# A change to a kernel

A Trainium2 kernel in raw Bass. Each change is traced through the code before it is run; then its result is given, and at the end why.

## The inputs

The reference program's inputs, by name, type and shape:

~~~text
x: float32 [6250, 128]
src: int32 [200000]
dst: int32 [200000]
edge_type_2: int32 [200000]
edge_type_64: int32 [200000]
edge_weight: float32 [200000]
L0_gnn_W_self: float32 [128, 128]
L0_gnn_b_self: float32 [128]
L0_gnn_W_msg: float32 [128, 128]
L0_gnn_b_msg: float32 [128]
L0_gnn_rel_emb: float32 [64, 128]
L1_gnn_W0: float32 [128, 128]
L1_gnn_b0: float32 [128]
L1_gnn_W1: float32 [128, 128]
L1_gnn_b1: float32 [128]
L1_gnn_attention: float32 [2, 4, 32]
L1_gnn_scale: float32 [2, 4, 32]
L1_gnn_offset: float32 [2, 4, 32]
L2_gnn_W_data: float32 [128, 128]
L2_gnn_b_data: float32 [128]
L2_gnn_W_control: float32 [128, 128]
L2_gnn_b_control: float32 [128]
L2_gnn_W_self: float32 [128, 128]
L2_gnn_b_self: float32 [128]
L3_gnn_W: float32 [128, 128]
L3_gnn_b: float32 [128]
~~~

## The kernel

This version passes the check below. Parts that the changes do not touch are left out, as marked.

~~~python
import concourse.bass as bass
from concourse import mybir
from contextlib import ExitStack
P = 128
ALU = mybir.AluOpType
ACT = mybir.ActivationFunctionType
AX = mybir.AxisListType
F32 = mybir.dt.float32
F32R = mybir.dt.float32r
BF16 = mybir.dt.bfloat16
I32 = mybir.dt.int32
U32 = mybir.dt.uint32
U8 = mybir.dt.uint8
RMAX = bass.bass_isa.ReduceOp.max
QUAD = 4
GROUP = 16
# ... lines 17 to 24 left out
def gnn_four_layers_kernel(nc, t, out):
    N, D = t["x"].shape
    E = t["src"].shape[0]
    REL = t["L0_gnn_rel_emb"].shape[0]
    RSHIFT = 19
    RECIP = -(-(1 << RSHIFT) // (-(-N // P)))
    NT = -(-N // P)
# ... lines 32 to 43 left out
    with ExitStack() as ctx:
        def sb(name, shape, dt, c=ctx):
            return c.enter_context(nc.sbuf_tensor(name, shape, dt))
        def sem(name, c=ctx):
            return c.enter_context(nc.semaphore(name))
        def ps(name, shape, c, dt=F32):
            return c.enter_context(nc.psum_tensor(name, shape, dt))
# ... lines 51 to 56 left out
        def equal(v, o, pairs, n, w, at=0):
# ... lines 58 to 64 left out
        def by_sixteens(rows):
            whole = rows // 16 * 16
            return [(0, whole)] + ([(whole, rows)] if rows > whole else [])
        def apart(eng):
            eng.sem_inc(passed, 1)
        iota_f = sb("iota_f", [P, P], F32)
        iota_b = sb("iota_b", [P, 2 * P], BF16)
        ident_f = sb("ident_f", [P, P], F32)
# ... lines 73 to 78 left out
        B = sb("B", [P, NT, P], F32)
        terms_at = nc.sbuf_base
        SUMS_BYTES = -(-NT * XW * 4 // 32) * 32
        ROW = 2 * P + 2
        terms = sb("terms", [P, (SUMS_BYTES + NT * ROW * 4) // 2], BF16)
        X = terms[:, 0:NT * 3 * P].rearrange("p (t s d) -> p t s d", s=3, d=P)
# ... lines 85 to 88 left out
        with ExitStack() as c1:
# ... lines 90 to 92 left out
            earlier = sb("earlier", [P, QUAD, P], F32, c1)
            before = earlier[:, QUAD - 1, :]
            after = sb("after", [P, P], F32, c1)
# ... lines 96 to 99 left out
            own = sb("own", [P, COLS], F32, c1)
            bucket = sb("bucket", [NT, NT], F32, c1)
            key = sb("key", [P, COLS + GROUP], F32, c1)
            rec = early[:, 0:(COLS + GROUP) * REC // 2].bitcast(F32).rearrange("p (c w) -> p c w", w=REC // 4)
            null = sb("null", [P, 8 * GROUP, REC // 4], F32, c1)
            run = sb("run", [NT, 2, 2, NT], F32, c1)
# ... lines 106 to 109 left out
            loads = sem("loads", c1)
            ends = sem("ends", c1)
            pads = sem("pads", c1)
            consts = sem("consts", c1)
# ... lines 114 to 119 stand in the diff
            pdst = sb("pdst", [P, COLS], I32, c0)
            esrc = sb("esrc", [P, COLS], I32, c0)
            edst = sb("edst", [P, COLS], I32, c0)
            ety2 = sb("ety2", [P, COLS], I32, c0)
            ety64 = sb("ety64", [P, COLS], I32, c0)
            ew = sb("ew", [P, COLS], F32, c0)
            with nc.Block() as block:
                full = E // COLS
                rest = E - full * COLS
                def load_edges(eng, tl, name, done):
                    for a, b in by_sixteens(full):
                        eng.dma_start(tl[a:b, :], t[name][a * COLS:b * COLS].rearrange("(p c) -> p c", c=COLS)).then_inc(done, 16)
                    if rest:
                        eng.dma_start(tl[full:full + 1, 0:rest], t[name][full * COLS:E].rearrange("(p c) -> p c", p=1)).then_inc(done, 16)
                LOAD = 16 * (len(by_sixteens(full)) + (1 if rest else 0))
                @block.scalar
                def _(act):
                    act.wait_ge(pads, 5)
                    for tl, name in ((ety2, "edge_type_2"), (ety64, "edge_type_64"), (ew, "edge_weight")):
                        load_edges(act, tl, name, loads)
                @block.sync
                def _(sp):
# ... lines 142 to 147 stand in the diff
                    step = 8 * GROUP
                    n = 0
                    for a in range(0, NREC, step):
# ... lines 151 to 156 stand in the diff
                            base=PAD, channel_multiplier=0).then_inc(pads, 1)
                    gp.iota(edst[:, :].rearrange("p (a b) -> p a b", a=PADS), pattern=[[1, PADS], [0, COLS // PADS]],
                            base=PAD, channel_multiplier=0).then_inc(pads, 1)
                    gp.iota(iota_f[:, :], pattern=[[1, P]], base=0, channel_multiplier=0,
                            allow_small_or_imprecise_dtypes=True).then_inc(consts, 1)
                    gp.iota(iota_b[:, :], pattern=[[1, 2 * P]], base=0, channel_multiplier=0,
                            allow_small_or_imprecise_dtypes=True).then_inc(consts, 1)
                    gp.iota(bucket[:, :], pattern=[[1, NT]], base=0, channel_multiplier=NT,
                            allow_small_or_imprecise_dtypes=True).then_inc(consts, 1)
                    for m, v in ((ident_f, 0.0), (ident_b, 0.0), (earlier.rearrange("p k n -> p (k n)"), 1.0), (after, 1.0)):
                        gp.memset(m[:, :], v).then_inc(pool_step, 1)
                    gp.memset(ones_f[:, :], 1.0).then_inc(consts, 1)
                    gp.memset(zero_b[:, :], 0.0).then_inc(consts, 1)
# ... lines 170 to 175 stand in the diff
                                         base=0, pattern=[[-1, P]], channel_multiplier=1).then_inc(consts, 1)
                    gp.affine_select(out=before, in_=before, compare_op=ALU.is_gt, fill=0.0,
                                     base=0, pattern=[[-1, P]], channel_multiplier=1).then_inc(consts, 1)
                    gp.affine_select(out=after[:, :], in_=after[:, :], compare_op=ALU.is_gt, fill=0.0,
                                     base=0, pattern=[[1, P]], channel_multiplier=-1).then_inc(consts, 1)
                @block.vector
                def _(v):
                    n = [0]
                    def link(ins):
                        n[0] += 1
                        ins.then_inc(prep, 1)
                        v.wait_ge(prep, n[0])
                    v.memset(ety2[:, :], 0).then_inc(pads, 1)
                    v.memset(ety64[:, :], 0).then_inc(pads, 1)
                    v.memset(ew[:, :], 0.0).then_inc(pads, 1)
                    link(v.memset(null[:, :, :], 0.0))
                    v.memset(null_h[:, :, H_DL:H_DL + 2], -1.0).then_inc(null_ok, 1)
                    v.memset(null_h[:, :, H_SL:H_SL + 2], -1.0).then_inc(null_ok, 1)
                    for a in (td_b, ts64_b, key):
                        link(v.memset(a[:, COLS:COLS + GROUP], 0.0))
                    for a in (ts_p, td_p):
                        link(v.memset(a[:, COLS:COLS + GROUP, :], 0.0))
                    link(v.memset(rec[:, COLS:COLS + GROUP, :], 0.0))
                    v.wait_ge(ends, 2 * LOAD)
                    def place_and_tile(p, e):
                        link(v.tensor_scalar(p[:, :], e[:, :], float(RECIP), None, ALU.mult))
                        link(v.tensor_scalar(p[:, :], p[:, :], RSHIFT, None, ALU.logical_shift_right))
                        link(v.scalar_tensor_tensor(out=e[:, :], in0=p[:, :], scalar=-float(NT), in1=e[:, :], op0=ALU.mult, op1=ALU.add))
                    place_and_tile(psrc, esrc)
                    link(v.tensor_copy(ts_p[:, 0:COLS, :], twice(esrc[:, :], COLS)))
                    place_and_tile(pdst, edst)
                    link(v.tensor_copy(td_p[:, 0:COLS, :], twice(edst[:, :], COLS)))
                    v.wait_ge(consts, 12)
            with ExitStack() as c2:
                pH = ps("pH", [NT, 512], c2)
                pB = ps("pB", [P, 512], c2)
# ... lines 212 to 215 left out
                incl = sb("incl", [NT, NT], F32, c2)
                hot = sem("hot", c2)
                filled = sem("filled", c2)
# ... lines 219 to 224 stand in the diff
                    def _(v):
                        def onehots(g_first, par):
                            cols = bass.ds(g_first, GROUP)
# ... lines 228 to 234 left out
                        v.tensor_scalar(rec_8[:, 0:COLS, B_REL], ety64[:, :], 0.0, float(REL - 1), ALU.max, ALU.min)
                        v.wait_ge(filled, 3)
                        v.tensor_tensor(key[:, 0:COLS], key[:, 0:COLS], edst[:, :], ALU.add)
                        v.scalar_tensor_tensor(out=own[:, :], in0=edst[:, :], scalar=float(P), in1=own[:, :], op0=ALU.mult, op1=ALU.add)
                        v.wait_ge(counted, 2 * HN + 3)
                        n = [0]
                        def link(ins):
                            n[0] += 1
                            ins.then_inc(ostep, 1)
                            v.wait_ge(ostep, n[0])
# ... lines 245 to 248 left out
                        link(v.tensor_tensor(cnt[:, :], incl[:, :], cnt[:, :], ALU.subtract))
                        link(v.tensor_tensor(cnt[:, :], cnt[:, :], bucket[:, :], ALU.subtract))
                        v.wait_ge(tri_done, 2)
                        link(v.tensor_scalar(cnt[:, :], cnt[:, :], pB[0:NT, 0:1], float(BUCKETS - 1), ALU.add, ALU.add))
                        link(v.tensor_scalar(run[:, :, 1, :], cnt[:, :].unsqueeze(1).broadcast_to([NT, 2, NT]),
                                             float(P), None, ALU.mult))
                        link(v.tensor_copy(n_over[:, :], pB[0:1, 8:9]))
                    @block.scalar
                    def _(act):
                        act.activation(key[:, 0:COLS], esrc[:, :], ACT.Copy, scale=64.0).then_inc(filled, 1)
                        act.activation(own[:, :], esrc[:, :], ACT.Copy, scale=float(NT * P)).then_inc(filled, 1)
                        act.activation(ts64_b[:, 0:COLS], esrc[:, :], ACT.Copy, scale=64.0).then_inc(filled, 1)
                        act.activation(td_b[:, 0:COLS], edst[:, :], ACT.Copy)
                        act.activation(rec_h[:, 0:COLS, H_SL:H_SL + 2], twice(psrc[:, :], COLS), ACT.Copy)
# ... lines 263 to 273 stand in the diff
                                for k in range(GROUP):
                                    mm = pe.matmul(pH[:, 0:NT], hts[:, par, k, 0:NT], htd[:, par, k, 0:NT], start=False, stop=False, skip_group_check=True)
                                mm.then_inc(counted, 1)
                        pe.matmul(pH[:, 0:NT], zero_b[:, 0:NT], zero_b[:, 0:NT], start=False, stop=True, skip_group_check=True).then_inc(counted, 1)
                        pe.wait_ge(ostep, 5)
                        pe.matmul(pB[0:NT, 0:1], after[0:NT, 0:NT], incl[:, NT - 1:NT], start=True, stop=True).then_inc(tri_done, 1)
                        pe.matmul(pB[0:1, 8:9], incl[:, NT - 1:NT], ones_f[0:NT, 0:1], start=True, stop=True).then_inc(tri_done, 1)
            c0.close()
            with ExitStack() as c2:
# ... lines 283 to 286 left out
                s_deg = sem("s_deg", c2)
                hT = sb("hT", [NT, 2, QUAD, P], F32, c2)
                junk = sb("junk", [P, 2, QUAD, QUAD * P], F32, c2)
# ... lines 290 to 297 left out
                pK = [ps(f"pK{i}", [P, 512], c2) for i in range(2)]
                pT = [ps(f"pT{i}", [P, 512], c2) for i in range(2)]
                pG = [ps(f"pG{i}", [P, 512], c2) for i in range(2)]
                pR = ps("pR", [P, 512], c2)
                DEPTH = 2
# ... lines 303 to 305 left out
                s_ht = sem("s_ht", c2)
                s_run = sem("s_run", c2)
                s_look = sem("s_look", c2)
                s_rank = sem("s_rank", c2)
                s_base = sem("s_base", c2)
# ... lines 311 to 336 stand in the diff
                        v.sem_inc(s_rank, DEPTH)
                        v.sem_inc(s_base, DEPTH)
                        def hot(g, par):
                            cols = bass.ds(g * GROUP, GROUP)
# ... lines 341 to 344 left out
                        def places(g, par, hf):
                            h = 2 * g + hf
                            mine = slice(hf * HALF, (hf + 1) * HALF)
                            cols = bass.ds(g * GROUP + hf * HALF, HALF)
                            v.wait_ge(s_base, (h + 1) * (HALF // QUAD) + 2)
                            v.tensor_reduce(base[:, mine, :], prod[:, mine, :, :], AX.X, ALU.add).then_inc(s_pos, 1)
# ... lines 351 to 353 left out
                            v.scalar_tensor_tensor(out=far[:, mine], in0=base[:, mine, 0], scalar=float(P), in1=base[:, mine, 1],
                                                   op0=ALU.is_ge, op1=ALU.mult).then_inc(s_pos, 1)
# ... lines 356 to 360 left out
                            v.tensor_scalar(posl[:, mine], pos[:, mine], P - 1, None, ALU.bitwise_and).then_inc(s_pos, 1)
                            v.tensor_scalar(posh[:, mine], pos[:, mine], 7, None, ALU.logical_shift_right).then_inc(s_pos, 1)
                            v.wait_ge(s_pos, h * 8 + 7)
# ... lines 364 to 369 stand in the diff
                                g = 2 * i + par
                                for w in range(GROUP // QUAD):
                                    q = g * (GROUP // QUAD) + w
                                    v.wait_ge(s_turned, q + 1)
                                    for k in range(QUAD):
                                        col = w * QUAD + k
# ... lines 376 to 381 stand in the diff
                                    if w % 2 == 1:
                                        places(g, par, w // 2)
                                    if w == 1:
                                        hot(g + 1, 1 - par)
                        v.wait_ge(s_deg, 1)
                        v.tensor_copy(dego[:, :], pR[0:NT, NTE:NTE + P]).then_inc(s_deg, 1)
                        v.wait_ge(s_deg, 3)
                        v.tensor_scalar(degs[:, :], pG[0][:, 0:NT], 1.0, None, ALU.add).then_inc(s_deg, 1)
                        v.wait_ge(s_deg, 5)
                        v.reciprocal(deg_out[:, :], degs[:, :]).then_inc(s_deg, 1)
                        n = [0]
                        def link(ins):
                            n[0] += 1
                            ins.then_inc(s_link, 1)
# ... lines 396 to 421 stand in the diff
                        pe.matmul(pR[0:NT, 0:2 * P], zero_b[:, 0:NT], iota_b[:, :], start=True, stop=False, skip_group_check=True)
                        def keys_and_turn(q, w, par, g):
                            pe.wait_ge(s_rank, q + 1)
                            for k in range(QUAD):
                                col = g * GROUP + w * QUAD + k
                                for part, st in ((ts64_b, True), (td_b, False)):
                                    pe.matmul(pK[w % 2][:, k * P:(k + 1) * P], part[:, bass.ds(col, 1)].broadcast_to([P, P]), ident_b[:, :], start=st, stop=not st)
                            pe.wait_ge(s_ht, q + 1)
# ... lines 430 to 435 stand in the diff
                            for par in range(2):
                                g = 2 * i + par
                                for w in range(GROUP // QUAD):
                                    q = g * (GROUP // QUAD) + w
                                    pe.wait_ge(s_run, q + 1)
                                    for k in range(QUAD):
                                        pe.matmul(pR[0:NT, 0:NTE + P], hts[:, par, w * QUAD + k, 0:NT], htd[:, par, w * QUAD + k, :], start=False, stop=False, skip_group_check=True)
                                    if w + 1 < GROUP // QUAD:
# ... lines 444 to 446 left out
                                        keys_and_turn(q + 1, 0, 1 - par, g + 1)
                                    pe.wait_ge(s_ht, q + 3)
                                    pe.wait_ge(s_base, q + 1)
# ... lines 450 to 490 stand in the diff
                                for w in range(GROUP // QUAD):
                                    q = g * (GROUP // QUAD) + w
                                    act.wait_ge(s_turned, q + 1)
# ... lines 494 to 525 stand in the diff
                            for k in range(g * HALF, (g + 1) * HALF):
                                gp.indirect_dma_start(rec_d, bass.IndirectOffsetOnAxis(ap=idx[:, k:k + 1], axis=0), rec[:, k, :], None).then_inc(s_sent[g % 2], 16)
                        gp.wait_ge(s_sent[0], 2 * NG2 * 16 * HALF)
                        gp.wait_ge(s_sent[1], 2 * NG2 * 16 * HALF)
# ... lines 530 to 533 left out
        A = sb("A", [P, NT, XW], F32)
# ... lines 535 to 574 left out
        def aggregate_shared(mode, name, acc):
            by_source = mode in ("relation", "typed")
            wide = 2 * P if by_source else P
# ... lines 578 to 580 left out
            with ExitStack() as c:
# ... lines 582 to 597 left out
                with nc.Block() as block:
                    if mode == "relation":
                        @block.sync
                        def _(sp):
                            sp.wait_ge(s_block, 16)
                            sp.dma_start(recs[:, :, :], records[:, 0:RC, :]).then_inc(s_recs, 16)
                        @block.gpsimd
                        def _(gp):
                            gp.memset(acc[:, :, :], 0.0).then_inc(s_clear, 1)
                    @block.vector
                    def _(v):
                        v.sem_inc(s_acc, 2 * PAIR)
# ... lines 610 to 612 left out
                        def codes(o):
# ... lines 614 to 620 left out
                            if mode == "typed":
                                v.scalar_tensor_tensor(out=over_rel[:, :, :], in0=twice(over_8[:, :, B_TYPE], NOB), scalar=float(P), in1=osl,
                                                       op0=ALU.mult, op1=ALU.add).then_inc(s_codes, 1)
# ... lines 624 to 648 left out
                        def add(o, j):
                            for par in range(2):
# ... lines 651 to 653 left out
                                for k in range(PAIR):
                                    v.wait_ge(s_acc, (g + 2) * PAIR + k)
                                    dst = acc[:, bass.ds(bs[k], 1), 0:width].rearrange("p a w -> p (a w)")
                                    ins = v.tensor_tensor(dst, dst, pO[par][:, k, 0:width], ALU.add)
                                    if mode == "typed":
# ... lines 659 to 661 left out
                                        ins = v.tensor_tensor(number, number, pC[par][:, k, 0:1], ALU.add)
# ... lines 663 to 687 left out
                    def _(act):
                        act.sem_inc(s_cs, DEPTH)
                        def evacuate(g, par):
                            act.wait_ge(s_c, g + 3)
                            act.wait_ge(s_o, g + 1)
                            act.activation(Cs[:, par, :, :], pC[par][:, :, :], ACT.Copy).then_inc(s_cs, 1)
                        act.dma_start(over[:, :, :], records[:, BUCKETS:BUCKETS + NOB, :]).then_inc(s_block, 16)
                        count = act.value_load(n_over[0:1, 0:1], min_val=0, max_val=NOV)
                        def block_of_chunks(o):
                            if not isinstance(o, int):
                                act.wait_ge(s_acc, 2 * PAIR + o * NOB)
                                act.dma_start(over[:, :, :], records[:, bass.ds(o * NOB + BUCKETS, NOB), :]).then_inc(s_block, 16)
# ... lines 700 to 715 left out
                    def _(pe):
                        pe.sem_inc(s_c, DEPTH)
                        pe.sem_inc(s_o, DEPTH)
                        def table(g, par):
# ... lines 720 to 723 left out
                            for k in range(PAIR):
                                if by_source:
                                    mm = pe.matmul(pC[par][:, k, 0:P], h1[:, par, k, 0:P], h2[:, par, k, :], start=True, stop=True)
                                    if mode == "relation":
                                        mm = pe.matmul(pC[par][:, k, P:2 * P], h3[:, par, k, :], h2[:, par, k, :], start=True, stop=True)
                                    else:
                                        mm = pe.matmul(pC[par][:, k, P:2 * P], h1[:, par, k, P:2 * P], h2[:, par, k, :], start=True, stop=True)
                                else:
                                    mm = pe.matmul(pC[par][:, k, :], h2[:, par, k, :], h1[:, par, k, :], start=True, stop=True)
                            mm.then_inc(s_c, 1)
                        count = pe.value_load(n_over[0:1, 0:1], min_val=0, max_val=NOV)
                        def block_of_chunks(o):
                            pe.wait_ge(s_codes, o * CONV + CONV)
                            apart(pe)
                            with pe.Fori(0, NJ) as j:
                                i = o * NJ + j
                                with pe.If(i * (2 * PAIR) < count):
                                    table(2 * i, 0)
                                    table(2 * i + 1, 1)
                                    for par in range(2):
# ... lines 744 to 747 left out
                                        for k in range(PAIR):
# ... lines 749 to 751 left out
                                            if mode == "weighted":
                                                mm = pe.matmul(o_k, Cs[:, par, k, :], A[:, bass.ds(As[k], 1), :].rearrange("p a w -> p (a w)"), start=True, stop=True)
                                            elif mode == "typed":
                                                for h in range(2):
                                                    for s in range(2):
                                                        mm = pe.matmul(pO[par][:, k, h * P:(h + 1) * P], Cs[:, par, k, h * P:(h + 1) * P],
                                                                       Xr[:, bass.ds(As[k], 1), s * P:(s + 1) * P].rearrange("p a w -> p (a w)"), start=(s == 0), stop=(s == 1))
                                                mm = pe.matmul(pC[par][:, k, 0:2], Cs[:, par, k, P:2 * P], Xr[:, 0, 2 * P:ROW], start=True, stop=True)
                                            elif mode == "plain":
                                                for s in range(2):
                                                    mm = pe.matmul(o_k, Cs[:, par, k, 0:P], Xr[:, bass.ds(As[k], 1), s * P:(s + 1) * P].rearrange("p a w -> p (a w)"),
                                                                   start=(s == 0), stop=(s == 1))
                                            else:
                                                for s in range(3):
                                                    mm = pe.matmul(o_k, Cs[:, par, k, 0:P], X[:, bass.ds(As[k], 1), s, :].rearrange("p a w -> p (a w)"),
                                                                   start=(s == 0), stop=(s == 2 and not by_source))
                                                if mode == "relation":
                                                    for s in range(3):
                                                        mm = pe.matmul(o_k, Cs[:, par, k, P:2 * P], relx[:, s, :], start=False, stop=(s == 2))
# ... lines 771 to 777 left out
        def aggregate_own(mode, name, acc, k):
# ... lines 779 to 784 left out
            NHB = 4 if mode == "relation" else 2
            AHEAD = 3 if mode == "relation" else 2
            nW, nB, nV = len(WEIGHTS[k]), len(BIASES[k]), len(VECTORS[k])
            with ExitStack() as c:
# ... lines 789 to 819 left out
                WT = sb(f"nWT{name}", [P, nW, P], F32, c) if nW else None
# ... lines 821 to 830 left out
                xT = sb(f"nxT{name}", [P, QUAD, P], F32, c) if nW else None
                wnat = xT[:, 0:nW, :] if nW else None
# ... lines 833 to 856 left out
                SUMS = len(pO)
# ... lines 858 to 860 left out
                s_load = sem(f"n_load{name}", c) if k < 4 else None
# ... lines 862 to 871 left out
                s_bare, s_term, s_wt = [sem(f"{n}{name}", c) if k == 2 else None for n in ("t_bare", "t_term", "t_wt")]
# ... lines 873 to 895 left out
                with nc.Block() as block:
                    @block.sync
                    def _(sp):
# ... lines 899 to 920 left out
                        if k == 4:
                            last = P - 1
# ... lines 923 to 935 left out
                    if k in (1, 2):
                        @block.gpsimd
                        def _(gp):
                            if mode == "weighted":
                                for i in range(NT):
                                    w = recs[:, i * NT:(i + 1) * NT, F_W]
                                    if i >= 2:
                                        gp.wait_ge(s_hot, (i - 1) * NQ)
                                    gp.tensor_copy(wt[:, i % 2, :, 0, :], twice(w, NT)).then_inc(s_term, 1)
                                    gp.wait_ge(s_term, 3 * i + 1)
                                    if i >= 1:
                                        gp.wait_ge(s_wt, i)
                                    gp.tensor_tensor(wrest, w, wt[:, i % 2, :, 0, 0], ALU.subtract).then_inc(s_term, 1)
                                    gp.wait_ge(s_term, 3 * i + 2)
                                    gp.tensor_copy(wt[:, i % 2, :, 1, :], twice(wrest, NT)).then_inc(s_term, 1)
                                    gp.wait_ge(s_term, 3 * i + 3)
                                    gp.tensor_tensor(wt[:, i % 2, :, 2, :], twice(wrest, NT), wt[:, i % 2, :, 1, :], ALU.subtract).then_inc(s_wt, 1)
                            gp.wait_ge(s_o, NT * U + PRE)
                            gp.memset(A1 if k == 1 else A[:, :, :], 0.0).then_inc(s_wiped, 1)
                            if k == 2:
                                gp.wait_ge(s_step, (NB - 1) * STEPS[k] + 3)
                                gp.memset(A1, 0.0).then_inc(s_wiped, 1)
                            gp.wait_ge(s_wiped, 1 if k == 1 else 3)
                    @block.vector
                    def _(v):
# ... lines 961 to 969 left out
                        def make(i, q):
# ... lines 971 to 980 left out
                            if mode == "weighted":
# ... lines 982 to 987 left out
                                ins = v.tensor_tensor(h1[:, par, 0:n, :, :].rearrange("p n s (a b) -> p n s a b", b=2),
# ... lines 989 to 1012 left out
                        def take(i):
# ... lines 1014 to 1017 left out
                            else:
# ... lines 1019 to 1028 left out
                                ins = v.tensor_tensor(dst, dst, total[:, 0, :], ALU.add)
                                if mode == "typed":
                                    ins = v.tensor_tensor(A1[:, i, 0:P], A1[:, i, 0:P], total[:, 1, :], ALU.add)
# ... lines 1032 to 1073 left out
                        def node(m, tl, q):
# ... lines 1075 to 1209 left out
                            if k == 3:
# ... lines 1211 to 1218 left out
                                if at == (0, 5):
                                    after()
                                    for j in range(G7):
                                        ins = v.scalar_tensor_tensor(out=sqr[:, j, :], in0=vec[:, 1, :], scalar=A1[:, m * G7 + j, P:P + 1], in1=sqr[:, j, :],
# ... lines 1223 to 1304 left out
                    def _(act):
# ... lines 1306 to 1396 left out
                        def batch(o, m):
                            for tl in range(G7):
                                i = o * G7 + tl
                                for u in range(U):
                                    n = cut[u + 1] - cut[u]
                                    if mode == "typed":
                                        G = i * U + u
# ... lines 1404 to 1445 left out
                    def _(pe):
                        pe.sem_inc(s_c, PRE)
                        pe.sem_inc(s_o, PRE)
                        def table(i, u):
                            G = i * U + u
# ... lines 1451 to 1453 left out
                            for j in range(cut[q + 1] - cut[q]):
                                if mode == "weighted":
                                    for s in range(3):
                                        mm = pe.matmul(pC[u % 2][:, j, :], bare[G % 3][:, j, 0, :], h1[:, q % NHB, j, s, :], start=s == 0, stop=s == 2)
# ... lines 1458 to 1460 left out
                                mm = pe.matmul(pC[u % 2][:, j, :], lhsT, rhs, start=True, stop=True)
# ... lines 1462 to 1598 left out
                    def _(v):
                        v.tensor_reduce(gm[:, 0, :], q.rearrange("p t h -> p h t"), AX.X, ALU.max).then_inc(s_gm, 1)
                        v.wait_ge(s_gp, 1)
                        v.tensor_tensor(q, q, gm[:, 1, :].unsqueeze(1).broadcast_to([P, NT, HEADS]), ALU.subtract).then_inc(s_e, 1)
                        v.wait_ge(s_ex, 1)
                        h = A[:, :, 0:P].rearrange("p t (h d) -> p t h d", h=HEADS)
                        v.tensor_tensor(h, h, q.unsqueeze(3).broadcast_to([P, NT, HEADS, DV]), ALU.mult).then_inc(s_e, 1)
                    @block.gpsimd
                    def _(gp):
                        gp.wait_ge(s_gm, 1)
                        gp.partition_all_reduce(gm[:, 1, :], gm[:, 0, :], P, RMAX).then_inc(s_gp, 1)
                    @block.scalar
                    def _(act):
                        act.wait_ge(s_e, 1)
                        act.activation(q, q, ACT.Exp).then_inc(s_ex, 1)
# ... lines 1614 to 1619 left out
                    def _(v):
                        v.tensor_scalar(high[:, :, :].bitcast(I32), A[:, T, 0:P].bitcast(I32), -(1 << 12), None, ALU.bitwise_and).then_inc(s_r, 1)
                        v.wait_ge(s_r, NB)
                        v.tensor_tensor(Xr[:, T, P:2 * P], A[:, T, 0:P], high[:, :, :], ALU.subtract).then_inc(s_x1, 1)
                    @block.scalar
                    def _(act):
                        act.wait_ge(s_r, NB)
                        act.activation(Xr[:, T, 0:P], high[:, :, :], ACT.Copy).then_inc(s_x0, 1)
# ... lines 1628 to 1657 left out
~~~

## The check

Each version is built for the chip and then run in the instruction-level simulator with its race detector on. The run must end, and the outputs must be finite and agree with the reference within bounds. A version can fail by a data race, a semaphore race, a deadlock, NaN or inf, wrong values, a read of memory that it has not written, or a refusal by the build. The simulator fills memory that was never written with NaN and refuses most reads of bytes that still belong to an earlier tile.

## Change 1, to the kernel above

~~~diff
--- before.py
+++ after.py
@@ -114,6 +114,13 @@
             pool_step = sem("pool_step", c1)
             prep = sem("prep", c1)
             null_ok = sem("null_ok", c1)
+            WT = sb("WT0", [P, 2, P], F32, c1)
+            wnat = sb("wnat0", [P, 3, P], F32, c1)
+            relT = sb("relT0", [P, REL], F32, c1)
+            bias = sb("bias0", [P, 2, P], F32, c1)
+            s_pad = sem("s_pad0", c1)
+            s_load = sem("s_load0", c1)
+            s_xin = sem("s_xin0", c1)
             nulled = sem("nulled", c1)
             c0 = ExitStack()
             psrc = sb("psrc", [P, COLS], I32, c0)
@@ -142,6 +149,11 @@
                     sp.wait_ge(pads, 5)
                     for tl, name in ((esrc, "src"), (edst, "dst")):
                         load_edges(sp, tl, name, ends)
+                    for j, w in enumerate(("L0_gnn_W_msg", "L0_gnn_W_self")):
+                        sp.dma_start(wnat[:, j, :], t[w]).then_inc(s_load, 16)
+                    sp.dma_start(wnat[0:REL, 2, :], t["L0_gnn_rel_emb"]).then_inc(s_load, 16)
+                    for j, w in enumerate(("L0_gnn_b_msg", "L0_gnn_b_self")):
+                        sp.dma_start(bias[:, j, :], t[w].rearrange("(a n) -> a n", a=1).broadcast_to([P, P])).then_inc(s_load, 16)
                     sp.wait_ge(null_ok, 2)
                     r = rec_d.rearrange("(p c) w -> p (c w)", p=P)
                     W = REC // 4
@@ -151,6 +163,12 @@
                         b = min(a + step, NREC)
                         sp.dma_start(r[:, a * W:b * W], null[:, 0:b - a, :].rearrange("p c w -> p (c w)")).then_inc(nulled, 16)
                         n += 16
+                    last = P - 1
+                    assert 0 < N - last * NT < NT
+                    sp.wait_ge(s_pad, 1)
+                    for a, b in by_sixteens(last):
+                        sp.dma_start(B[a:b, :, :], t["x"][a * NT:b * NT, :].rearrange("(p t) d -> p t d", t=NT)).then_inc(s_xin, 16)
+                    sp.dma_start(B[last:P, 0:N - last * NT, :], t["x"][last * NT:N, :].rearrange("(p t) d -> p t d", p=P - last)).then_inc(s_xin, 16)
                 @block.gpsimd
                 def _(gp):
                     gp.iota(esrc[:, :].rearrange("p (a b) -> p a b", b=PADS), pattern=[[0, COLS // PADS], [1, PADS]],
@@ -170,6 +188,8 @@
                     gp.memset(one_b[:, :], 1.0).then_inc(consts, 1)
                     gp.memset(eps[:, 0:1], 1e-5).then_inc(consts, 1)
                     gp.memset(eps[:, 1:2], 1e-9).then_inc(consts, 1)
+                    gp.memset(B[96:P, N - (P - 1) * NT:NT, :], 0.0).then_inc(s_pad, 1)
+                    gp.wait_ge(s_pad, 1)
                     gp.wait_ge(pool_step, 4)
                     for m in (ident_f, ident_b):
                         gp.affine_select(out=m[:, :], in_=m[:, :], compare_op=ALU.not_equal, fill=1.0,
@@ -219,6 +239,8 @@
                 counted = sem("counted", c2)
                 ostep = sem("ostep", c2)
                 tri_done = sem("tri_done", c2)
+                pW = ps("pW", [P, 512], c2)
+                w_turned = sem("w_turned", c2)
                 HN = COLS // (2 * GROUP)
                 with nc.Block() as block:
                     @block.vector
@@ -263,11 +285,18 @@
                         act.activation(rec_h[:, 0:COLS, H_DL:H_DL + 2], twice(pdst[:, :], COLS), ACT.Copy)
                         act.activation(rec_8[:, 0:COLS, B_TS], esrc[:, :], ACT.Copy)
                         act.activation(rec_8[:, 0:COLS, B_TD], edst[:, :], ACT.Copy)
+                        act.wait_ge(w_turned, 3)
+                        act.activation(WT[:, :, :].rearrange("p w n -> p (w n)"), pW[:, 0:2 * P], ACT.Copy)
+                        act.activation(relT[:, :], pW[:, 2 * P:2 * P + REL], ACT.Copy)
                         act.wait_ge(loads, 3 * LOAD)
                         act.activation(rec[:, 0:COLS, F_W], ew[:, :], ACT.Copy)
                     @block.tensor
                     def _(pe):
                         pe.matmul(pH[:, 0:NT], zero_b[:, 0:NT], zero_b[:, 0:NT], start=True, stop=False, skip_group_check=True).then_inc(counted, 2)
+                        pe.wait_ge(s_load, 16 * 5)
+                        for w in range(2):
+                            pe.transpose(pW[:, w * P:(w + 1) * P], wnat[:, w, :], ident_f[:, :]).then_inc(w_turned, 1)
+                        pe.transpose(pW[:, 2 * P:2 * P + REL], wnat[0:REL, 2, :], ident_f[0:REL, 0:REL]).then_inc(w_turned, 1)
                         with pe.Fori(0, HN) as i:
                             for par in range(2):
                                 pe.wait_ge(hot, 2 * i + par + 1)
@@ -311,26 +340,23 @@
                 s_pos = sem("s_pos", c2)
                 s_idx = sem("s_idx", c2)
                 s_sent = [sem(f"s_sent{i}", c2) for i in range(2)]
-                WT = sb("WT0", [P, 2, P], F32, c2)
-                wnat = sb("wnat0", [P, 3, P], F32, c2)
-                relT = sb("relT0", [P, REL], F32, c2)
                 rel_r = sb("rel_r0", [REL, P], F32, c2)
-                bias = sb("bias0", [P, 2, P], F32, c2)
-                xT = sb("xT0", [P, 2, QUAD, P], F32, c2)
-                msg = junk[:, 0, 0, :].rearrange("p (n d) -> p n d", d=P)
-                s_pad = sem("s_pad0", c2)
-                s_load = sem("s_load0", c2)
+                xs = sb("xs0", [P, P], F32, c2)
+                s_xs = sem("s_xs0", c2)
+                xT = sb("xT0", [P, P], F32, c2)
+                msg = sb("msg0", [P, P], F32, c2)
+                pL = ps("pL", [P, 3, P], c2)
                 s_wt = sem("s_wt0", c2)
-                s_wc = sem("s_wc0", c2)
                 s_link = sem("s_link0", c2)
                 s_tp = sem("s_tp0", c2)
                 s_xt = sem("s_xt0", c2)
                 s_y = sem("s_y0", c2)
-                s_done = sem("s_done0", c2)
+                s_lin = sem("s_lin0", c2)
                 QUADS = COLS // QUAD
-                PARTS = [(a, min(a + QUAD, NT)) for a in range(0, NT, QUAD)]
-                LOADS0 = 16 * (6 + len(by_sixteens(P - 1)))
                 NG2 = COLS // (2 * GROUP)
+                assert NG2 == NT
+                LIN = 7
+                XIN = 16 * (1 + len(by_sixteens(P - 1)))
                 with nc.Block() as block:
                     @block.vector
                     def _(v):
@@ -364,6 +390,29 @@
                             v.scalar_tensor_tensor(out=idx[:, cols], in0=posl[:, mine], scalar=float(NREC), in1=posh[:, mine],
                                                    op0=ALU.mult, op1=ALU.add).then_inc(s_idx, 1)
                             v.sem_inc(s_pos, 1)
+                        def linear(i, slot):
+                            def term(s):
+                                return X[:, bass.ds(i, 1), s, :].rearrange("p a d -> p (a d)")
+                            def done(n):
+                                v.wait_ge(s_lin, i * LIN + n + 1)
+                            own_x = B[:, bass.ds(i, 1), :].rearrange("p a d -> p (a d)")
+                            if slot == 4:
+                                v.wait_ge(s_y, i + 1)
+                                v.tensor_tensor(msg[:, :], pL[:, 1, :], bias[:, 0, :], ALU.add).then_inc(s_lin, 1)
+                                v.tensor_tensor(own_x, own_x, pL[:, 2, :], ALU.add).then_inc(s_lin, 1)
+                            if slot == 5:
+                                done(2)
+                                v.tensor_scalar(term(0), msg[:, :], 1.0, None, ALU.mult).then_inc(s_lin, 1)
+                            if slot == 6:
+                                done(3)
+                                v.tensor_tensor(msg[:, :], msg[:, :], term(0), ALU.subtract).then_inc(s_lin, 1)
+                                v.tensor_tensor(own_x, own_x, bias[:, 1, :], ALU.add).then_inc(s_lin, 1)
+                                done(5)
+                                v.tensor_scalar(term(1), msg[:, :], 1.0, None, ALU.mult).then_inc(s_lin, 1)
+                            if slot == 7:
+                                done(6)
+                                v.tensor_tensor(term(2), msg[:, :], term(1), ALU.subtract).then_inc(s_lin, 1)
+                        v.sem_inc(s_lin, 1)
                         hot(0, 0)
                         with v.Fori(0, NG2) as i:
                             for par in range(2):
@@ -376,6 +425,7 @@
                                         ins = v.scalar_tensor_tensor(out=junk[:, w % 2, k, 0:(k + 1) * P], in0=pK[w % 2][:, 0:(k + 1) * P], scalar=key[:, bass.ds(g * GROUP + col, 1)],
                                                                      in1=earlier[:, QUAD - 1 - k:QUAD, :].rearrange("p k n -> p (k n)"), op0=ALU.is_equal, op1=ALU.mult, accum_out=rank[:, par, col:col + 1])
                                     ins.then_inc(s_rank, 1)
+                                    linear(i, par * (GROUP // QUAD) + w)
                                     v.wait_ge(s_look, q + 3)
                                     v.tensor_tensor(prod[:, w * QUAD:(w + 1) * QUAD, :, :], pG[w % 2][:, 0:QUAD * 2 * NT].rearrange("p (k a b) -> p k a b", k=QUAD, a=2),
                                                     htd[:, par, w * QUAD:(w + 1) * QUAD, 0:NT].unsqueeze(2).broadcast_to([P, QUAD, 2, NT]), ALU.mult).then_inc(s_base, 1)
@@ -396,26 +446,12 @@
                             v.wait_ge(s_link, n[0])
                         link(v.memset(relx[:, :, :], 0.0))
                         v.memset(relw[:, P:P + 1], 1.0)
-                        v.wait_ge(s_wt, 4)
+                        v.wait_ge(s_wt, 1)
                         link(v.tensor_copy(relw[:, 0:P], pK[1][0:REL, 0:P]))
                         link(v.tensor_copy(relx[0:REL, 0, :], pK[1][0:REL, 0:P]))
                         link(v.tensor_tensor(rel_r[:, :], pK[1][0:REL, 0:P], relx[0:REL, 0, :], ALU.subtract))
                         link(v.tensor_copy(relx[0:REL, 1, :], rel_r[:, :]))
                         link(v.tensor_tensor(relx[0:REL, 2, :], rel_r[:, :], relx[0:REL, 1, :], ALU.subtract))
-                        for j, (a, b) in enumerate(PARTS):
-                            y = msg[:, 0:b - a, :]
-                            Y = [p[j % 2][:, 0:(b - a) * P].rearrange("p (n d) -> p n d", d=P) for p in (pT, pG)]
-                            x = B[:, a:b, :]
-                            wide = [bias[:, w, :].unsqueeze(1).broadcast_to([P, b - a, P]) for w in range(2)]
-                            v.wait_ge(s_y, j + 1)
-                            link(v.tensor_tensor(y, Y[0], wide[0], ALU.add))
-                            link(v.tensor_scalar(X[:, a:b, 0, :], y, 1.0, None, ALU.mult))
-                            link(v.tensor_tensor(y, y, X[:, a:b, 0, :], ALU.subtract))
-                            link(v.tensor_scalar(X[:, a:b, 1, :], y, 1.0, None, ALU.mult))
-                            link(v.tensor_tensor(X[:, a:b, 2, :], y, X[:, a:b, 1, :], ALU.subtract))
-                            link(v.tensor_tensor(x, x, Y[1], ALU.add))
-                            link(v.tensor_tensor(x, x, wide[1], ALU.add))
-                            v.sem_inc(s_done, 1)
                     @block.tensor
                     def _(pe):
                         pe.sem_inc(s_look, DEPTH)
@@ -430,6 +466,16 @@
                             for k in range(QUAD):
                                 mm = pe.matmul(pT[w % 2][0:NT, k * P:(k + 1) * P], hts[:, par, w * QUAD + k, 0:NT], ident_b[:, :], start=True, stop=True)
                             mm.then_inc(s_turned, 1)
+                        def turn_x(i):
+                            pe.wait_ge(s_lin, i * LIN + 1)
+                            pe.wait_ge(s_xs, i + 1)
+                            pe.transpose(pL[:, 0, :], xs[:, :], ident_f[:, :]).then_inc(s_tp, 1)
+                        def project_x(i):
+                            pe.wait_ge(s_xt, i + 1)
+                            for w in range(2):
+                                mm = pe.matmul(pL[:, 1 + w, :], xT[:, :], WT[:, w, :], start=True, stop=True)
+                            mm.then_inc(s_y, 1)
+                        pe.sem_inc(s_tp, 1)
                         pe.wait_ge(s_hot, 1)
                         keys_and_turn(0, 0, 0, 0)
                         with pe.Fori(0, NG2) as i:
@@ -450,41 +496,20 @@
                                     for k in range(QUAD):
                                         mm = pe.matmul(pG[w % 2][:, k * 2 * NT:(k + 1) * 2 * NT], hT[:, w % 2, k, :], run[:, w % 2, :, :].rearrange("p a b -> p (a b)"), start=True, stop=True)
                                     mm.then_inc(s_look, 1)
+                                    if (par, w) == (0, 1):
+                                        turn_x(i)
+                                    if (par, w) == (0, 3):
+                                        project_x(i)
                         pe.matmul(pR[0:NT, 0:2 * P], zero_b[:, 0:NT], iota_b[:, :], start=False, stop=True, skip_group_check=True).then_inc(s_deg, 1)
                         pe.wait_ge(s_deg, 2)
                         pe.wait_ge(s_base, QUADS + DEPTH)
                         pe.transpose(pG[0][:, 0:NT], dego[:, :], ident_f[0:NT, 0:NT]).then_inc(s_deg, 1)
-                        pe.wait_ge(s_load, LOADS0)
                         pe.wait_ge(s_rank, QUADS + DEPTH)
-                        for w in range(2):
-                            pe.transpose(pK[0][:, w * P:(w + 1) * P], wnat[:, w, :], ident_f[:, :]).then_inc(s_wt, 1)
-                        pe.transpose(pK[0][:, 2 * P:2 * P + REL], wnat[0:REL, 2, :], ident_f[0:REL, 0:REL]).then_inc(s_wt, 1)
-                        pe.wait_ge(s_wc, 2)
                         pe.matmul(pK[1][0:REL, 0:P], relT[:, :], WT[:, 0, :], start=True, stop=True).then_inc(s_wt, 1)
-                        pe.wait_ge(s_link, 6)
-                        pe.wait_ge(s_deg, 6)
-                        pe.wait_ge(s_ht, QUADS + DEPTH)
-                        def turn_x(j):
-                            a, b = PARTS[j]
-                            if j >= 2:
-                                pe.wait_ge(s_xt, j - 1)
-                            for k in range(b - a):
-                                mm = pe.transpose(pK[j % 2][:, k * P:(k + 1) * P], B[:, a + k, :], ident_f[:, :])
-                            mm.then_inc(s_tp, 1)
-                        turn_x(0)
-                        for j, (a, b) in enumerate(PARTS):
-                            if j + 1 < len(PARTS):
-                                turn_x(j + 1)
-                            pe.wait_ge(s_xt, j + 1)
-                            if j >= 2:
-                                pe.wait_ge(s_done, j - 1)
-                            for w, p in enumerate((pT, pG)):
-                                for k in range(b - a):
-                                    mm = pe.matmul(p[j % 2][:, k * P:(k + 1) * P], xT[:, j % 2, k, :], WT[:, w, :], start=True, stop=True)
-                            mm.then_inc(s_y, 1)
                     @block.scalar
                     def _(act):
                         act.sem_inc(s_ht, DEPTH)
+                        act.wait_ge(s_xin, XIN)
                         with act.Fori(0, NG2) as i:
                             for par in range(2):
                                 g = 2 * i + par
@@ -494,32 +519,17 @@
                                     act.wait_ge(s_look, q + 1)
                                     act.activation(run[:, w % 2, 0, :], pR[0:NT, 0:NT], ACT.Copy).then_inc(s_run, 1)
                                     act.activation(hT[:, w % 2, :, :].rearrange("p k n -> p (k n)"), pT[w % 2][0:NT, 0:QUAD * P], ACT.Copy).then_inc(s_ht, 1)
+                                    if (par, w) == (0, 0):
+                                        act.wait_ge(s_tp, i + 1)
+                                        act.wait_ge(s_lin, i * LIN + 1)
+                                        act.activation(xs[:, :], B[:, bass.ds(i, 1), :].rearrange("p a d -> p (a d)"), ACT.Copy).then_inc(s_xs, 1)
+                                    if (par, w) == (0, 2):
+                                        act.wait_ge(s_tp, i + 2)
+                                        act.activation(xT[:, :], pL[:, 0, :], ACT.Copy).then_inc(s_xt, 1)
                         act.wait_ge(s_deg, 4)
                         act.activation(degs[:, :], degs[:, :], ACT.Sqrt).then_inc(s_deg, 1)
-                        act.wait_ge(s_wt, 3)
-                        act.activation(WT[:, :, :].rearrange("p w n -> p (w n)"), pK[0][:, 0:2 * P], ACT.Copy).then_inc(s_wc, 1)
-                        act.activation(relT[:, :], pK[0][:, 2 * P:2 * P + REL], ACT.Copy).then_inc(s_wc, 1)
-                        for j, (a, b) in enumerate(PARTS):
-                            act.wait_ge(s_tp, j + 1)
-                            if j >= 2:
-                                act.wait_ge(s_y, j - 1)
-                            act.activation(xT[:, j % 2, 0:b - a, :].rearrange("p n d -> p (n d)"), pK[j % 2][:, 0:(b - a) * P], ACT.Copy).then_inc(s_xt, 1)
-                    @block.sync
-                    def _(sp):
-                        for j, w in enumerate(("L0_gnn_W_msg", "L0_gnn_W_self")):
-                            sp.dma_start(wnat[:, j, :], t[w]).then_inc(s_load, 16)
-                        sp.dma_start(wnat[0:REL, 2, :], t["L0_gnn_rel_emb"]).then_inc(s_load, 16)
-                        for j, w in enumerate(("L0_gnn_b_msg", "L0_gnn_b_self")):
-                            sp.dma_start(bias[:, j, :], t[w].rearrange("(a n) -> a n", a=1).broadcast_to([P, P])).then_inc(s_load, 16)
-                        last = P - 1
-                        assert 0 < N - last * NT < NT
-                        sp.wait_ge(s_pad, 1)
-                        for a, b in by_sixteens(last):
-                            sp.dma_start(B[a:b, :, :], t["x"][a * NT:b * NT, :].rearrange("(p t) d -> p t d", t=NT)).then_inc(s_load, 16)
-                        sp.dma_start(B[last:P, 0:N - last * NT, :], t["x"][last * NT:N, :].rearrange("(p t) d -> p t d", p=P - last)).then_inc(s_load, 16)
                     @block.gpsimd
                     def _(gp):
-                        gp.memset(B[96:P, N - (P - 1) * NT:NT, :], 0.0).then_inc(s_pad, 1)
                         gp.wait_ge(nulled, 16 * -(-NREC // (8 * GROUP)))
                         for g in range(4 * NG2):
                             gp.wait_ge(s_idx, g + 1)
~~~

### Trace

1. The hunks in order.
- 114: `WT`, `wnat`, `relT`, `bias`, `s_pad`, `s_load` move to `c1`; `s_xin` is new.
- 142: SP loads the weights and biases in the first block, five DMAs on `s_load`.
- 151: SP loads `x` into `B` after `s_pad`, counted on `s_xin`.
- 170: GpSimd zeroes `B[96:P, ...]` and waits on `s_pad`.
- 219: new PSUM `pW` [P, 512] and `w_turned`.
- 263: PE transposes `wnat` into `pW`; ACT copies `pW` into `WT` and `relT`.
- 311: new `xs`, `xT`, `msg` ([P, P] fp32), PSUM `pL` [P, 3, P], `s_xs`, `s_lin`, `LIN = 7`, `XIN`.
- 364, 376: VectorE `linear(i, slot)` inside its `Fori`.
- 396: `s_wt` wait drops to 1; the `PARTS` loop goes.
- 430, 450: PE `turn_x` and `project_x` inside its loop; the old tail goes.
- 494: ACT copies `B` to `xs` and `pL[:, 0, :]` to `xT`; the SP section goes.

2. The loads. `by_sixteens(127)` gives (0, 112) and (112, 127), so SP issues three `x` DMAs, and `XIN = 16 * 3 = 48` is the full count. The loaded rows of partitions 96 to 126 overlap the memset, and `sp.wait_ge(s_pad, 1)` puts the memset first. `s_load` receives 5 × 16 = 80, and PE waits for `16 * 5`, again the full count. The Trainium skill, "DMA: Bandwidth & Descriptors", states that only the whole increment means the data has landed; both waits take the whole.

3. `pW`, `WT`, `relT`. Three transposes each add 1 to `w_turned`; ACT reads after `act.wait_ge(w_turned, 3)`, and nothing writes `pW` afterwards. `pH`, `pB` and `pW` take one bank each. `ident_f` is finished by the first block's `consts`. `WT` and `relT` are read by PE only in the next block, as `key` and `own` already cross that boundary. `bias` landed before PE passed `s_load`.

4. PSUM in the loop block. `pK`, `pT`, `pG` take two banks each, `pR` one, and `pL` is 3 × 128 × 4 = 1536 bytes, one bank. That gives eight among the printed lines; lines 283 to 305 are left out in part. All three slices of `pL` share a bank, so its users must not overlap. PE's transpose waits `s_lin >= 7i + 1`, the end of trip i−1's `linear`. ACT reads slice 0 after `s_tp >= i + 2`. The matmuls wait `s_xt >= i + 1`. VectorE reads after `s_y >= i + 1`. The chain is serial, so there is no bank conflict.

5. Counting `s_lin`. It starts at 1. Slot 4 adds 2, slot 5 adds 1, slot 6 adds 3, slot 7 adds 1: seven, equal to `LIN`. Trip 0: `done(2)` waits 3, after both slot-4 ops; `done(3)` waits 4, after `term(0)`; `done(5)` waits 6; `done(6)` waits 7; the trip ends at 8. Trip 1 starts at 8, which is `1 * 7 + 1`. Trip 10 has `done(2)` at 73 and ends at 78. The last trip ends at 7·NT + 1. Every value is reached by VectorE's own increments.

6. Can the engines wait in a cycle? In trip i, PE's `turn_x` follows `s_look` for w=1 and needs `s_xs`, which ACT gives at q = 8i after `s_tp >= i + 1` (initial 1 plus i turns). ACT at (0, 2) needs `s_tp >= i + 2`; PE needs ACT's `s_run` for q = 8i+2 only after `turn_x`, and ACT raises it before that wait. ACT's wait on `s_lin >= 7i + 1` at q = 8i needs VectorE's slot 7 at q = 8i−1, which follows `s_turned >= 8i` and precedes `v.wait_ge(s_look, q + 3)`. PE has long issued `project_x(i-1)`. VectorE's slot 4 needs `s_y`, issued after PE's look at w=3, which needs `s_base` only for q = 8i+1. No cycle appears.

7. `xs`, `xT`, `B`. ACT rewrites `xs` after `s_tp >= i + 1`, so the previous transpose has read it. `xT` is rewritten after `s_tp >= i + 2`, which follows `s_lin` and thus `s_y` of trip i−1. VectorE writes `B[:, i]` after `s_y`, downstream of ACT's read. In slot 6 `own_x + bias` rereads slot 4's write, ordered by `done(3)`. The arithmetic matches the removed loop, and `assert NG2 == NT` makes the loop cover every tile; the values behind that assertion are left out.

8. `msg` across trips. Slot 7 of trip i−1 reads `msg`; slot 4 of trip i writes it after `s_y >= i + 1`. That matmul follows `pe.wait_ge(s_lin, 7i + 1)` through `s_tp` and `s_xt`, so the read has completed. The slot 6 subtraction writes `msg` after `done(3)` covers slot 5's read.

9. The move of the writes to `X`. `X` is a view of `terms`. `rec = early[:, 0:(COLS + GROUP) * REC // 2].bitcast(F32)` is a view of `early`, whose definition (lines 85 to 92) is left out; the division by 2 shows a 2-byte tensor, and `terms` is BF16. Before the change `X` was written only after VectorE's loop, behind `s_y`. At that time GpSimd could still be scattering `rec[:, k, :]`, waiting on `s_sent` only at the block end, so the passing code already had `X` writes unordered with those reads. That reasoning alone does not close it, but an overlap would have raced in the passing version; the views are therefore disjoint, at least for the late columns. For early columns likewise no wait linked VectorE to `s_sent` in the printed lines. Other views such as `ts_p`, `td_b` are read inside the loop, and whether they alias `X` is left out. This stays open.

10. Removed waits. `pe.wait_ge(s_link, 6)`, `s_deg 6` and `s_ht` guarded reuse of `pK`, `pT`, `pG`, which no longer happens. The `pK[1]` matmul keeps `s_rank >= QUADS + DEPTH`, and VectorE reads at `s_wt >= 1`, the only increment now.

11. Operands. `xs` exists so that the transpose reads a static address; ACT and VectorE take `bass.ds(i, 1)` SBUF operands. Each VectorE op has at most one PSUM input, and all PSUM outputs are fp32 from PE. The `act.wait_ge(s_lin, ...)` thresholds fall on trip ends, each met by one increment; `s_tp`, `s_xs`, `s_xt`, `s_y` have one engine incrementing. SBUF: about 4 KiB moves to `c1` while `xT` shrinks from 4096 bytes to 512; the total cannot be formed.

12. Weighing. The printed lines show no certain fault. Open points are an alias under `X` written during the loop, SBUF space in the first phase, and register use for the new dynamic thresholds. The riskiest new access is PE's transpose into `pL` against VectorE's reads of the same bank, closed by `pe.wait_ge(s_lin, i * LIN + 1)`. The version is expected to pass.

Verdict before the run: it passes the check (chance of passing: 62 in 100).

### Result

The version failed with a data race.

~~~text
RaceCondition: Serialization hazard (Pool instruction with Q7 core 6 writing SBUF partitions 96-111 then Pool instruction with Q7 core 0 writing SBUF partitions 96-111): the earlier instruction is Pool instruction #19 and engine Pool is only synchronized with Pool instructions through #4 when the current instruction issues; two Q7 cores both reading, or both writing, the same 16 SBUF partitions at the same time can corrupt data and hang the Pool engine (seen on trn2 hardware). Make the Pool engine wait for the earlier instruction's completion before it issues the current one.
Earlier instruction:
I-129 :  PL Memset out=[dt.float32@eps_set+1:[[2, 128], [1, 1]]] mode=Const constant=814313567  update:S[consts]++1
Current instruction:
I-130 :  PL Memset out=[dt.float32@B_set+605568:[[6272, 32], [1, 2816]]] mode=Const constant=0  update:S[s_pad0]++1
~~~

## Trying a fix

The message names the `eps` memset of value 1e-9, I-129, Pool instruction #19, as the earlier instruction, and the zeroing of `B[96:P, ...]`, I-130, as the current one. The first covers 128 partitions, so core 6 writes 96-111. The second has 32 partitions from 96; cores are counted from the operand's start, so core 0 writes 96-111. The line added at hunk 170 set this off: its only new wait, on `s_pad`, stands behind the memset. A repair can complete all earlier Pool work before it. `consts` then stands at eight: three iotas, the memsets of `ones_f`, `zero_b` and `one_b`, and two of `eps`; the four selects bring the later 12. Waiting for 8 directly before the memset includes #19 and keeps the early padding. The other printed Pool operands in this block start at partition 0.

~~~diff
--- before.py
+++ after.py
@@ -189,4 +189,5 @@
                     gp.memset(eps[:, 0:1], 1e-5).then_inc(consts, 1)
                     gp.memset(eps[:, 1:2], 1e-9).then_inc(consts, 1)
+                    gp.wait_ge(consts, 8)
                     gp.memset(B[96:P, N - (P - 1) * NT:NT, :], 0.0).then_inc(s_pad, 1)
                     gp.wait_ge(s_pad, 1)
~~~

The eighth `consts` increment belongs to the memset named in the message, and the four selects that add the rest come after the wait, so 8 is reached and is exact. `gp.wait_ge(s_pad, 1)` already guards the change back to full-height operands. The wait on `consts` needs only GpSimd's own earlier instructions, so no cycle arises. The build was passed before this message. What remains is a fault that this one hid, mainly an alias under `X` written during the loop. Chance of passing: 80 in 100.

The patched version passed the check.

The run confirms that the wait on `consts` closes the hazard and that no hidden fault follows in the check; the patched version was not run on a chip. The patch cures the fault. It gives up only the overlap of the zeroing with the Pool work before it. The zeroing could perhaps instead open GpSimd's section, with its wait on `s_pad` directly behind it; that form was not run.

## Why change 1 failed

The deciding rule comes from the message: two Q7 cores must not both write, or both read, the same 16 SBUF partitions at once; here it applied although the bytes are disjoint. The Trainium skill, "GPSIMD Engine Reference", agrees that consecutive Pool instructions are no barrier between cores. Before the change the zeroing opened GpSimd's section of a later block, with no printed Pool instruction before it there. The message reports harm on trn2; this pair was not run on a chip.

The trace in hindsight. No step visited the Pool neighbours of the moved memset. Step 2 tested it only against the DMAs: "`sp.wait_ge(s_pad, 1)` puts the memset first". The trace passed over the order between Pool instructions on disjoint tensors. The printed hunk showed the memset starting at partition 96 directly after a full-width one, with a wait added behind it and none in front. That one-sided `gp.wait_ge(s_pad, 1)` was the cue.

Step 12's "The printed lines show no certain fault" is false. The counts of steps 2, 4 and 5 recount correctly. The open points of steps 9 and 12 (an alias under `X`, SBUF space, registers) named no fault that the check met: the patched version keeps those lines unchanged and passes.

To carry over. When a GpSimd compute instruction is moved in among others, compare the start partitions of their SBUF operands, writes against writes and reads against reads. Where different starts put two cores on the same 16 partitions, check that Pool waits on the completion of the earlier instruction before it issues the later one, on both sides of the moved instruction, even where the tensors are disjoint.
